# A change to a kernel

A Trainium2 kernel in raw Bass. Each change is traced through the code before it is run; then its result is given, and at the end why.

## The inputs

From the reference program:

~~~python
kernel_name = 'mk_gps_d1_gnn_r32_65b0d6'
~~~

The reference program's inputs, by name, type and shape:

~~~text
x: float32 [3125, 256]
src: int32 [53125]
dst: int32 [53125]
edge_weight: float32 [53125]
L0_gnn_W: float32 [256, 256]
L0_gnn_b: float32 [256]
L0_mix_Wqkv: float32 [768, 256]
L0_mix_ln1_g: float32 [256]
L0_mix_ln1_b: float32 [256]
L0_mix_W1: float32 [256, 256]
L0_mix_b1: float32 [256]
L0_mix_W2: float32 [256, 256]
L0_mix_b2: float32 [256]
L0_mix_ln2_g: float32 [256]
L0_mix_ln2_b: float32 [256]
L0_ffn_Wr: float32 [256, 8]
L0_ffn_br: float32 [8]
L0_ffn_W1: float32 [8, 256, 512]
L0_ffn_b1: float32 [8, 512]
L0_ffn_W2: float32 [8, 512, 256]
L0_ffn_b2: float32 [8, 256]
L0_ffn_gamma: float32 [256]
L0_ffn_beta: float32 [256]
~~~

## The kernel

This version passes the check below. Parts that the changes do not touch are left out, as marked.

~~~python
import concourse.bass as bass
from concourse import mybir
from contextlib import ExitStack, contextmanager
def gps_layer_program(nc, x, row, col, weight, gnn_wT, gnn_b, qkv_wT, ln1_g, ln1_b, mix_w1T, mix_b1,
                      mix_w2T, mix_b2, ln2_g, ln2_b, router_w, router_b, exp_w1, exp_b1, exp_w2, exp_b2,
                      ffn_g, ffn_b, out, xg_dram):
    f32, bf16, i32, u32 = mybir.dt.float32, mybir.dt.bfloat16, mybir.dt.int32, mybir.dt.uint32
    f32r = mybir.dt.float32r
    ALU, ACT, AX = mybir.AluOpType, mybir.ActivationFunctionType, mybir.AxisListType
    P = 128
    N, C = out.shape
    TILES = x.shape[0] // P
    PAIRS = TILES // 2
    LAST = N - (TILES - 1) * P
    H, HD = 8, C // 8
    HH = H // 2
    CC = C // P
    EPS_ATTN, EPS_LN = 1e-6, 1e-5
    NE, FF = exp_w1.shape[0], exp_w1.shape[2]
    FJ = FF // P
    TOPK = 2
    CAPACITY = float(-(-N * 5 // (4 * NE)))
    EK = row.shape[1]
    GC = 13
# ... lines 25 to 27 left out
    HAND = 6
    HANDS = 3
    RC = HANDS * HAND
    ROUNDS = 2 * PAIRS
    COLS = -(-(EK + TILES - 1) // HAND) * HAND
# ... lines 33 to 39 left out
    EARLY = PAIRS // 2
    assert NBLK == PAIRS and NBLK % 2 == 0 and NH == 8
    ctx = ExitStack()
    with ctx:
        def sb(name, shape, dt=f32):
            return scope.enter_context(nc.sbuf_tensor(name, shape, dt))
        def sem(name):
            return ctx.enter_context(nc.semaphore(name))
        scope = ctx
        X = sb("X", [P, TILES * C])
        XN = sb("XN", [P, TILES * C])
        XS = sb("XS", [P, 2, C])
        ST = sb("ST", [P, TILES * 6])
        MV = sb("MV", [P, TILES, 2])
        SD = sb("SD", [P, TILES])
        RS = sb("RS", [P, TILES])
        NM = sb("NM", [P, TILES])
# ... lines 57 to 59 left out
        eps_ln = sb("eps_ln", [P, 1])
        ident = sb("ident", [P, P])
        iota = sb("iota", [P, P])
        iota_c = sb("iota_c", [P, COLS])
        ones = sb("ones", [P, P])
# ... lines 65 to 67 left out
        zeros = sb("zeros", [P, P])
        RW = sb("RW", [P, CC, NE])
        RB = sb("RB", [1, NE])
        mhalf = sb("mhalf", [P, 1])
# ... lines 72 to 173 left out
        HS = sb("HS", [P, CC, 2, P])
        scope.close()
        scope = ctx
        QH = sb("QH", [P, CC, TILES * P], f32r)
# ... lines 178 to 183 stand in the diff
        W1H = sb("W1H", [P, TOPK, CC, FF], f32r)
        W1L = sb("W1L", [P, TOPK, CC, FF], f32r)
        W2H = sb("W2H", [P, NH, C], f32r)
        W2L = sb("W2L", [P, NH, C], f32r)
        FB1 = sb("FB1", [P, TOPK, FJ])
        FB2 = sb("FB2", [P, TOPK, C])
# ... lines 190 to 192 left out
        YN = sb("YN", [P, 2, C])
        YO = sb("YO", [P, 2, C])
        ST3 = sb("ST3", [P, 2, 6])
        MV3 = sb("MV3", [P, 2, 2])
# ... lines 197 to 203 stand in the diff
        scope = ctx
        HFH = sb("HFH", [P, 2, NH, BLK], f32r)
        HFL = sb("HFL", [P, 2, NH, BLK], f32r)
        bank = [ctx.enter_context(nc.psum_tensor(f"bank{n}", [P, 512], f32)) for n in range(8)]
# ... lines 208 to 278 left out
        hs_ready = sem("hs_ready")
        y_done = [sem(f"y_done{s}") for s in range(2)]
        y_used = [sem(f"y_used{s}") for s in range(2)]
        var2 = sem("var2")
# ... lines 283 to 295 stand in the diff
        mean_col = sem("mean_col")
        logits_done = sem("logits_done")
        r_shift = sem("r_shift")
        r_exp = sem("r_exp")
# ... lines 300 to 303 left out
        down_in = sem("down_in")
        w2_scaled = sem("w2_scaled")
        up_done = sem("up_done")
        gelu_done = sem("gelu_done")
# ... lines 308 to 314 stand in the diff
        v3_ready = sem("v3_ready")
        rs3_ready = sem("rs3_ready")
# ... lines 317 to 322 stand in the diff
        def toks(t, n=P):
            return bass.ds(t * P, n)
        def first_of(i):
            return isinstance(i, int) and i == 0
        def per_chunk(m, i, s, n):
            return m[:, bass.ds((4 * i + s) * GC, GC)].rearrange("p (k o) -> p k o", o=1).to_broadcast([P, GC, n])
        def per_row(n):
            return iota[:, 0:n].rearrange("p (o m) -> p o m", o=1).to_broadcast([P, GC, n])
        class Chain:
            def __init__(self, eng, s):
                self.eng, self.s, self.n, self.local = eng, s, 0, 0
            def mark(self, ins):
                ins.then_inc(self.s, 1)
                self.n = self.n + 1
                self.local += 1
            def settle(self):
                self.eng.wait_ge(self.s, self.n)
            def link(self, ins):
                self.mark(ins)
                self.settle()
            @contextmanager
            def loop(self, trips, per, first=0):
                base = self.n
                with self.eng.Fori(first, first + trips) as i:
# ... lines 347 to 351 left out
        def _(sp):
# ... lines 353 to 355 left out
            sp.dma_start(X[:, :].rearrange("p (t c) -> p t c", c=C),
# ... lines 357 to 363 left out
            for dst, src in ((B2R, mix_b2), (L2G, ln2_g), (L2B, ln2_b),
                             (FG, ffn_g), (FB, ffn_b), (GNB[:, :], gnn_b)):
                sp.dma_start(dst, src.to_broadcast([P, C])).then_inc(w_in, 16)
# ... lines 367 to 380 left out
            for e in range(TOPK):
                v = sp.value_load(RI[0:1, e:e + 1], min_val=0, max_val=NE - 1)
                sp.dma_start(FW1[:, e, :, :], exp_w1[bass.ds(v, 1), :, :].rearrange("e (c p) f -> p (e c) f", p=P)).then_inc(up_in, 16)
                sp.dma_start(FB1[:, e, :], exp_b1[bass.ds(v, 1), :, :].rearrange("e p j -> p (e j)")).then_inc(up_in, 16)
                chosen.append(v)
            for e, v in enumerate(chosen):
                sp.dma_start(FW2[:, e * FJ:(e + 1) * FJ, :], exp_w2[bass.ds(v, 1), :, :].rearrange("e (j p) d -> p (e j) d", p=P)).then_inc(down_in, 16)
                sp.dma_start(FB2[:, e, :], exp_b2[bass.ds(v, 1), :].to_broadcast([P, C])).then_inc(down_in, 16)
            def store_out(b, s, rows=P):
                sp.wait_ge(yo_ready[s], b + 1)
                sp.dma_start(out[bass.ds((2 * b + s) * P, rows), :], YO[0:rows, s, :]).then_inc(out_done[s], 16)
# ... lines 392 to 398 left out
        def _(pool):
# ... lines 400 to 431 left out
            pool.tensor_copy(iota_c[:, :], iota_i[:, :]).then_inc(pool_const, 1)
            def keep_xn(i, slots):
                for s in slots:
                    pool.wait_ge(xs_ready[s], i + 1)
                    pool.tensor_copy(XN[:, tile(2 * i + s)], XS[:, s, :]).then_inc(xn_kept[s], 1)
            with pool.Fori(0, PAIRS) as i:
# ... lines 438 to 442 left out
            chain.link(pool.tensor_tensor(L2B, L2B, GNB[:, :], ALU.add))
            with pool.Fori(0, TILES) as t:
                pool.tensor_tensor(X[:, tile(t)], X[:, tile(t)], L2B, ALU.add).then_inc(x_biased, 1)
            def columns_and_rows(i):
                for s in range(4):
# ... lines 448 to 450 left out
                    pool.tensor_tensor(AS[:, s, :, LC:2 * LC], LH[:, s, :, :], per_chunk(EPC, i, s, LC), ALU.mult).then_inc(ap_ready, 1)
            columns_and_rows(0)
            with pool.Fori(1, NG // 4) as i:
                columns_and_rows(i)
            GATHERED = 16 * HAND
            def stage(r, h):
# ... lines 457 to 460 left out
                pool.tensor_copy(IDXS[:, h, :], SIX[:, bass.ds(r * RC + h * HAND, HAND)]
                                 ).then_inc(idx_first if first else idx_staged[h], 1 if first else GATHERED)
            def gather(r, h):
# ... lines 464 to 469 left out
                for k in range(HAND):
                    pool.indirect_dma_start(RING[:, h * HAND + k, :], None, xg_dram,
                                            bass.IndirectOffsetOnAxis(ap=IDXS[:, h, k:k + 1], axis=0)
# ... lines 473 to 480 left out
            with pool.Fori(1, ROUNDS) as r:
                for h in range(HANDS):
                    stage(r, h)
                    gather(r, h)
# ... lines 485 to 498 stand in the diff
            def rstd3(n, s):
# ... lines 500 to 507 stand in the diff
                for s in range(2):
                    residuals(2 * b + (s + 2))
                    rstd3(2 * b + s, s)
# ... lines 511 to 515 left out
        def _(act):
            act.wait_ge(pool_const, 1)
            act.wait_ge(aggr_done, 1)
            act.activation(SD[:, :], MV[:, :, 1], ACT.Sqrt, bias=eps_ln[:, 0:1]).then_inc(std_ready, 1)
            act.wait_ge(rstd_ready, 1)
            def normalise(i, s):
                act.wait_ge(tp_done[s], i)
                act.wait_ge(xn_kept[s], i)
                act.activation(XS[:, s, :], X[:, tile(2 * i + s)], ACT.Identity, bias=NM[:, bass.ds(2 * i + s, 1)],
                               scale=RS[:, bass.ds(2 * i + s, 1)]).then_inc(xs_ready[s], 1)
            def xg_evacuate(h, q, s):
                act.wait_ge(g_done[s], 2 * h + (q + 1))
                act.wait_ge(xg_out[q], h * 16)
                act.copy(XGS[:, q, s, :], bank[1 + s][:, 0:C]).then_inc(xg_evac[s], 1)
            def xg_tiles(i, slots, following, before=None):
                for s in slots:
                    act.wait_ge(tp_done[s], i + 1)
                    act.wait_ge(g_done[s], i)
                    act.copy(XT[:, :, s, :], bank[3 * s][:, 0:C].rearrange("p (c n) -> p c n", n=P)).then_inc(xt_ready[s], 1)
                    if before:
                        xg_evacuate(*before, s)
                    if s in following:
# ... lines 538 to 541 left out
            with act.Fori(0, PAIRS // 2 - 1) as h:
# ... lines 543 to 550 left out
            def lanes(i, s):
# ... lines 552 to 557 left out
                act.activation(OI[:, s, :, :], LD[:, :, :], ACT.Relu, scale=-1.0, bias=ones[:, 0:1]).then_inc(oi_ready[s], 1)
# ... lines 559 to 579 left out
            def loop_a(i, slots):
                for s in slots:
                    act.wait_ge(a_tp[s], i)
                    act.copy(XS[:, s, :], XN[:, tile(2 * i + s)]).then_inc(a_xs[s], 1)
                for s in slots:
                    act.wait_ge(a_tp[s], i + 1)
                    act.wait_ge(q_done, i)
                    act.copy(XT[:, :, s, :], bank[s][:, 0:C].rearrange("p (c n) -> p c n", n=P)).then_inc(a_xt[s], 1)
                for s in slots:
                    act.wait_ge(kv_done[s], i + 1)
                    act.wait_ge(ks_ready[s], i)
                    act.activation(NK[:, s, :], bank[2 + s][:, 0:C], ACT.Relu, scale=-1.0).then_inc(nk_ready[s], 1)
                    act.activation(KR[:, s, :], bank[2 + s][:, 0:C], ACT.Relu)
                    act.wait_ge(kvacc_done[s], i)
                    act.copy(VX[:, s, :, 0:P], bank[2 + s][:, C:2 * C].rearrange("p (c n) -> p c n", n=P)).then_inc(vx_ready[s], 1)
                    act.wait_ge(nk_ready[s], i + 1)
                    act.activation(EXK[:, s, :], NK[:, s, :], ACT.Exp, scale=-1.0).then_inc(ek_ready[s], 1)
# ... lines 597 to 600 left out
                act.activation(NQ[:, :, 0:n], q, ACT.Relu, scale=-1.0).then_inc(nq_ready, 1)
                act.activation(QR[:, :, 0:n], q, ACT.Relu)
                act.wait_ge(nq_ready, i + 1)
                act.activation(EQ[:, :, 0:n], NQ[:, :, 0:n], ACT.Exp, scale=-1.0).then_inc(eq_ready, 1)
# ... lines 605 to 607 left out
            def b_query(i, slots):
                for s in slots:
                    act.wait_ge(t_done[s], i)
                    act.wait_ge(qt_ready, PAIRS + 1)
                    act.copy(QS[:, s, :, :], QT[:, :, toks(2 * i + s)]).then_inc(qs_ready[s], 1)
            def b_std(i, slots, m, var, sd):
                act.wait_ge(var, i + 1)
                act.activation(SD2[:, m, 0:len(slots)], MV2[:, m, 0:len(slots), 1], ACT.Sqrt, bias=eps_ln[:, 0:1]).then_inc(sd, 1)
            def b_normalise(i, slots):
                act.wait_ge(nm1, i + 1)
                act.wait_ge(x1tp, i)
                for s in slots:
                    act.activation(XS[:, s, :], TX[:, s, :], ACT.Identity, bias=NM2[:, s:s + 1],
                                   scale=RS2[:, 0, s:s + 1]).then_inc(x1_ready[s], 1)
            def b_hidden(i, slots):
# ... lines 623 to 626 left out
                turned = bank[0][:, 0:len(slots) * C].rearrange("p (s c n) -> p s c n", n=P, c=CC)
                for c in range(CC):
                    act.activation(XT[:, c, 0:len(slots), :], turned[:, :, c, :], ACT.Identity,
                                   bias=L1B[:, c:c + 1], scale=L1G[:, c:c + 1]).then_inc(x1t, 1)
                act.wait_ge(h_done, i + 1)
                for c in range(CC):
                    ins = act.activation(HS[:, c, 0:len(slots), :],
                                         bank[5][:, c * 2 * P:c * 2 * P + n].rearrange("p (s n) -> p s n", n=P),
                                         ACT.Gelu, bias=B1C[:, c:c + 1])
# ... lines 636 to 645 left out
            with act.Fori(2, PAIRS - 1) as i:
# ... lines 647 to 655 left out
            b_hidden(PAIRS - 1, (0, 1))
            b_std(PAIRS - 2, (0, 1), 1, var2, sd2)
            b_std(PAIRS, (0,), 0, var1, sd1)
            b_std(PAIRS - 1, (0, 1), 1, var2, sd2)
# ... lines 660 to 696 stand in the diff
                    act.wait_ge(up_done, b * NH + (n + 1))
                    if not first_of(b) or n >= UPS:
                        act.wait_ge(hl_ready, b * NH + (n + 1 - UPS))
                    if n == 0 and not (isinstance(b, int) and b < 2):
                        act.wait_ge(down_done[0], b - 1)
                        act.wait_ge(down_done[1], b - 1)
                    for into in (HF[:, s, 0:width], HFH[:, par, n, 0:width]):
                        ins = act.activation(into, bank[s][:, 0:width], ACT.Gelu, bias=FB1[:, n // FJ, n % FJ:n % FJ + 1])
# ... lines 705 to 707 left out
            with act.Fori(1, NBLK // 2) as j:
# ... lines 709 to 712 left out
        def _(dve):
            chain = Chain(dve, dve_step)
            V = nc.vector
            def bcast(ap, shape):
                return ap.to_broadcast(shape)
# ... lines 718 to 733 stand in the diff
                V.bn_stats(ST[:, bass.ds(t * 6, 6)], X[:, tile(t)]).then_inc(done, 1)
            def statistics(tiles, done):
                with dve.Fori(0, tiles // UN) as n:
                    for m in range(UN):
                        tile_statistics(n * UN + m, done)
# ... lines 739 to 744 left out
            chain.link(V.tensor_tensor(TMPI[:, :], EPCI[:, :], ELO[:, :], ALU.bitwise_or))
            chain.link(V.tensor_copy(EPC[:, :], TMPI[:, :]))
            dve.wait_ge(iota_ready, 1)
            with chain.loop(TILES // UN, UN) as n:
                for m in range(UN):
                    b = n * UN + m
                    chain.mark(V.tensor_scalar(OH[:, bass.ds(b, 1), :].rearrange("p a k -> p (a k)"), EBF[:, :],
                                               iota[:, bass.ds(b, 1)], None, ALU.is_equal))
            dve.wait_ge(x_in, 16)
            statistics(TILES, stats_done)
            dve.wait_ge(stats_done, TILES)
            mean_and_variance().then_inc(aggr_done, 1)
            chain.settle()
            dve.wait_ge(pool_const, 1)
            def running_counts(b):
                V.tensor_tensor_scan(SC[:, bass.ds(b, 1), :].rearrange("p a k -> p (a k)"), RESTART[:, :],
                                     OH[:, bass.ds(b, 1), :].rearrange("p a k -> p (a k)"), 0.0,
                                     ALU.mult, ALU.add).then_inc(counted, 1)
            for b in range(UN - 2):
                running_counts(b)
            dve.wait_ge(std_ready, 1)
            chain.link(V.reciprocal(RS[:, :], SD[:, :]))
            V.scalar_tensor_tensor(out=NM[:, :], in0=MV[:, :, 0], scalar=-1.0, in1=RS[:, :],
                                   op0=ALU.mult, op1=ALU.mult).then_inc(rstd_ready, 1)
            for b in range(UN - 2, UN):
                running_counts(b)
            with dve.Fori(1, TILES // UN) as n:
                for m in range(UN):
                    running_counts(n * UN + m)
# ... lines 774 to 776 left out
            chain.link(V.tensor_copy(CNT[:, HB:TILES, :], bank[5][:, 0:(TILES - HB) * NG].rearrange("p (b g) -> p b g", g=NG)))
            flat = lambda m: m[:, :, :].rearrange("p a b -> p (a b)")
            gb = lambda m: m[:, :, :].rearrange("p b g -> p g b")
            chain.link(V.tensor_tensor_scan(flat(Q1), flat(RSB), flat(CNT), 0.0, ALU.mult, ALU.add))
# ... lines 781 to 809 left out
            V.tensor_scalar(flat(TAB1), flat(LOFF), float(P), None, ALU.mult).then_inc(tables_ready, 1)
            V.tensor_scalar(CMP[:, :], iota_c[:, :], CBP[:, 0:1], None, ALU.is_ge).then_inc(bid_cmp, 1)
# ... lines 812 to 828 left out
            V.tensor_scalar(BID[0:1, ROUNDS, 0:COLS - whole], bank[6][0:1, whole:COLS],
                            -1.0, float(C), ALU.add, ALU.mult).then_inc(bid_ready, 1)
            dve.wait_ge(bid_ready, 1)
            def slot_rank(g):
                at = lambda s: bass.ds((2 * g + s) * GC, GC)
                so_far = chain.n
                for s in range(2):
                    dve.wait_ge(rank_done[s], g + 1)
                    dve.wait_ge(dve_step, so_far - 1 + s)
                    V.tensor_tensor(PRD[:, s, :, :], bank[4 + s][:, 0:TILES * GC].rearrange("p (b k) -> p b k", k=GC),
                                    OH[:, :, at(s)], ALU.mult).then_inc(rank_read[s], 1)
# ... lines 840 to 853 left out
            def pair_operands(i, j):
# ... lines 855 to 866 left out
                for s in pair:
                    dve.wait_ge(lh_ready, 4 * i + (s + 1))
                    V.tensor_tensor(AS[:, s, :, 0:LC], LH[:, s, :, :], per_chunk(EW, i, s, LC), ALU.mult).then_inc(as_ready, 1)
                dve.wait_ge(placed[j], i)
                V.tensor_scalar(OJ[:, j, :], iota_c[:, :], JPAIR[:, bass.ds(2 * i + j, 1)], None, ALU.is_equal).then_inc(oj_ready[j], 1)
# ... lines 872 to 892 left out
            def select(r, h, k):
                at = bass.ds(r * RC + (h * HAND + k), 1)
                V.tensor_scalar(SEL[:, k, :], iota[:, :], SLO[:, at], SW[:, at], ALU.is_equal, ALU.mult).then_inc(sel_ready[k % 2], 1)
            def add(base, r, h, k):
# ... lines 897 to 900 left out
                V.tensor_tensor(xt, bank[6 + s][:, 0:C], xt, ALU.add).then_inc(x_added[s], 1)
# ... lines 902 to 909 left out
            def a_feature(i, slots):
                for s in slots:
                    dve.wait_ge(ek_ready[s], i + 1)
                    dve.wait_ge(kvacc_done[s], i)
                    V.tensor_tensor(KS[:, s, :], KR[:, s, :], EXK[:, s, :], ALU.add).then_inc(ks_ready[s], 1)
                n = len(slots) * P
                dve.wait_ge(eq_ready, i + 1)
                V.tensor_tensor(QT[:, :, toks(2 * i, n)], QR[:, :, 0:n], EQ[:, :, 0:n], ALU.add).then_inc(qt_ready, 1)
# ... lines 918 to 927 left out
            for c in range(CC):
                ins = V.tensor_tensor(KVM[:, c, :], bank[4][:, c * VE:(c + 1) * VE], hmask[:, :], ALU.mult)
# ... lines 930 to 960 left out
            def b_x1(i, slots):
# ... lines 962 to 964 left out
                V.scalar_tensor_tensor(out=NM2[:, 0:n], in0=MV2[:, 0, 0:n, 0], scalar=-1.0, in1=RS2[:, 0, 0:n],
                                       op0=ALU.mult, op1=ALU.mult).then_inc(nm1, 1)
            def b_out(i, slots):
# ... lines 968 to 972 left out
                for s in slots:
                    V.scalar_tensor_tensor(out=TN[:, s, :], in0=bank[3 + s][:, 0:C], scalar=MV2[:, 1, s, 0:1],
                                           in1=L2G, op0=ALU.subtract, op1=ALU.mult).then_inc(y_used[s], 1)
            def b_update(i, slots, r, h, k):
                n = len(slots)
                dve.wait_ge(sd2, i + 1)
                chain.link(V.reciprocal(RS2[:, 1, 0:n], SD2[:, 1, 0:n]))
                for s in range(2):
                    dve.wait_ge(x_added[s], nth(r, h, k + 1 - s))
                for s in slots:
                    dve.wait_ge(y_used[s], i + 1)
                    xt = X[:, tile(2 * i + s)]
                    chain.mark(V.scalar_tensor_tensor(out=xt, in0=TN[:, s, :], scalar=RS2[:, 1, s:s + 1], in1=xt,
                                                      op0=ALU.mult, op1=ALU.add))
# ... lines 987 to 1010 left out
            b_update(PAIRS - 2, (0, 1), ROUNDS, 0, HAND)
            b_attend(PAIRS, (0,))
            b_out(PAIRS - 1, (0, 1))
# ... lines 1014 to 1036 stand in the diff
            V.tensor_copy(MEAN[:, :], bank[4][:, 0:CC]).then_inc(mean_col, 1)
            dve.wait_ge(logits_done, 1)
            chain.link(V.tensor_tensor(R[0:1, 0, :], bank[5][0:1, 0:NE], RB[:, :], ALU.add))
# ... lines 1040 to 1045 stand in the diff
                return V.tensor_scalar(dst, R[0:1, 11, 0:width], R[0:1, 1, 2:3], None, ALU.mult)
            chain.link(softmax(R[0:1, 0, :], R[0:1, 2, :], NE, 1))
            chain.link(V.tensor_scalar(R[0:1, 3, :], R[0:1, 2, :], float(N), 1.0, ALU.mult, ALU.max))
            chain.link(V.reciprocal(R[0:1, 4, :], R[0:1, 3, :]))
            chain.link(V.tensor_scalar(R[0:1, 5, :], R[0:1, 4, :], CAPACITY, 1.0, ALU.mult, ALU.min))
            chain.link(V.tensor_tensor(R[0:1, 6, :], R[0:1, 2, :], R[0:1, 5, :], ALU.mult))
            chain.link(softmax(R[0:1, 6, :], R[0:1, 7, :], NE, 2))
# ... lines 1053 to 1058 stand in the diff
            dve.wait_ge(wb_done, 1)
            chain.link(V.tensor_copy(WB[:, :], bank[6][:, 0:TOPK]))
            dve.wait_ge(down_in, 16 * 2 * TOPK)
            chain.link(V.tensor_scalar(B2C[:, :], FB2[:, 0, :], WB[:, 0:1], None, ALU.mult))
            V.scalar_tensor_tensor(out=B2C[:, :], in0=FB2[:, 1, :], scalar=WB[:, 1:2], in1=B2C[:, :],
                                   op0=ALU.mult, op1=ALU.add).then_inc(b2_ready, 1)
            for e in range(TOPK):
                chain.mark(V.tensor_scalar(FW2[:, e * FJ:(e + 1) * FJ, :], FW2[:, e * FJ:(e + 1) * FJ, :], WB[:, e:e + 1], None, ALU.mult))
            chain.settle()
            chain.link(V.tensor_copy(W2H[:, :, :], FW2[:, :, :]))
            V.tensor_tensor(W2L[:, :, :], FW2[:, :, :], W2H[:, :, :].bitcast(f32), ALU.subtract).then_inc(w2_scaled, 1)
            def split_hidden(b, par, ns, width=BLK):
                for n in ns:
                    s = n % UPS
                    dve.wait_ge(gelu_done, b * NH + (n + 1))
                    V.tensor_tensor(HFL[:, par, n, 0:width], HF[:, s, 0:width], HFH[:, par, n, 0:width].bitcast(f32),
                                    ALU.subtract).then_inc(hl_ready, 1)
            def out_statistics(b, s):
                dve.wait_ge(down_done[s], b + 1)
                dve.wait_ge(res_ready, 4 * b + 2 * (s + 1))
                V.tensor_tensor(Y[:, s, :], bank[4 + s][:, 0:C], XN[:, tile(2 * b + s)], ALU.add).then_inc(y_read[s], 1)
# ... lines 1080 to 1082 left out
                chain.link(V.bn_aggr(MV3[:, s, :], ST3[:, s, :]))
                V.tensor_scalar(VE3[:, s:s + 1], MV3[:, s, 1:2], EPS_LN, None, ALU.add).then_inc(v3_ready, 1)
            def out_norm(b, s):
                chain.mark(V.scalar_tensor_tensor(out=YN[:, s, :], in0=Y[:, s, :], scalar=MV3[:, s, 0:1], in1=FG,
                                                  op0=ALU.subtract, op1=ALU.mult))
# ... lines 1088 to 1090 left out
                V.scalar_tensor_tensor(out=YO[:, s, :], in0=YN[:, s, :], scalar=RS3[:, s:s + 1], in1=X[:, tile(2 * b + s)],
                                       op0=ALU.mult, op1=ALU.add).then_inc(yo_ready[s], 1)
            def out_step(b, par, before=True, width=BLK):
                split_hidden(b + 1, par, range(0, 4), width)
# ... lines 1095 to 1097 left out
                split_hidden(b + 1, par, range(4, 8), width)
# ... lines 1099 to 1110 left out
        def _(pe):
            T = nc.tensor
            pe.wait_ge(gw_in, 16)
            pe.wait_ge(pool_const, 1)
            def transpose_tile(into, src):
                for c in range(CC):
                    ins = T.transpose(into[:, c * P:(c + 1) * P], src[:, c * P:(c + 1) * P], ident[:, :])
                return ins
            def transpose_xn(i, s):
                pe.wait_ge(xs_ready[s], i + 1)
                pe.wait_ge(xt_ready[s], i)
                transpose_tile(bank[3 * s], XS[:, s, :]).then_inc(tp_done[s], 1)
# ... lines 1123 to 1140 left out
            T.matmul(bank[5][:, 0:(TILES - HB) * NG], onesb[:, :], last_k[:, HB:TILES, :], start=True, stop=True).then_inc(totals_done, 1)
# ... lines 1142 to 1146 left out
            T.matmul(bank[6][0:1, 0:COLS], ones[0:TILES, 0:1], CMP[0:TILES, :], start=True, stop=True).then_inc(bid_sum, 1)
            pe.wait_ge(tables_ready, 1)
            def rank(g, s):
                G = 2 * g + s
                pe.wait_ge(rank_read[s], g)
                at = bass.ds(G * GC, GC)
# ... lines 1153 to 1157 left out
                T.matmul(ps, row0[:, :], tab(TAB1), start=False, stop=True).then_inc(rank_done[s], 1)
# ... lines 1159 to 1172 left out
            def place(i, j):
# ... lines 1174 to 1176 left out
                T.matmul(bank[7][:, 0:COLS], GSP[:, j, :], OJ[:, j, :], start=False, stop=False, skip_group_check=True).then_inc(placed[j], 1)
# ... lines 1178 to 1190 left out
            T.matmul(bank[7][:, 0:COLS], zeros[:, :], iota_c[:, :], start=False, stop=True).then_inc(table_done, 1)
            def hand(r, h, ks=range(HAND)):
                for k in ks:
# ... lines 1194 to 1199 left out
                    T.matmul(bank[6 + s][:, 0:C], SEL[:, k, :], RING[:, h * HAND + k, :], start=True, stop=True).then_inc(chunk_mm[s], 1)
# ... lines 1201 to 1203 left out
            def a_transpose(i, slots):
                for s in slots:
                    pe.wait_ge(a_xs[s], i + 1)
                    pe.wait_ge(a_xt[s], i)
                    transpose_tile(bank[s], XS[:, s, :]).then_inc(a_tp[s], 1)
# ... lines 1209 to 1242 left out
            T.matmul(bank[4][:, 0:CC * VE], zeros[:, :], iota_c[:, 0:CC * VE], start=False, stop=True).then_inc(kv_summed, 1)
# ... lines 1244 to 1252 left out
            def b_transpose(i, slots):
                pe.wait_ge(x1t, i * CC)
                for s in slots:
                    pe.wait_ge(x1_ready[s], i + 1)
                    ins = transpose_tile(bank[0][:, s * C:(s + 1) * C], XS[:, s, :])
                ins.then_inc(x1tp, 1)
            def b_hidden(i, slots):
# ... lines 1260 to 1262 left out
                for h in range(CC):
                    for c in range(CC):
                        ins = T.matmul(bank[5][:, h * 2 * P:h * 2 * P + n], W1[:, c, h * P:(h + 1) * P],
                                       XT[:, c, 0:len(slots), :], start=(c == 0), stop=(c == CC - 1))
                ins.then_inc(h_done, 1)
            def b_project(i, slots):
                pe.wait_ge(hs_ready, i * CC + CC)
                for s in slots:
                    pe.wait_ge(y_used[s], i)
                    for h in range(CC):
                        T.matmul(bank[3 + s][:, 0:C], HS[:, h, s, :], W2[:, h, :], start=(h == 0), stop=False)
                    for c in range(CC):
                        T.matmul(bank[3 + s][:, c * P:(c + 1) * P], XT[:, c, s, :], ident[:, :], start=False, stop=False, skip_group_check=True)
                    T.matmul(bank[3 + s][:, 0:C], ones[0:1, :], B2R[0:1, :], start=False, stop=True).then_inc(y_done[s], 1)
# ... lines 1277 to 1281 left out
            def b_step(i, following):
# ... lines 1283 to 1286 left out
                b_attend(i + 1, following)
# ... lines 1288 to 1291 left out
            with pe.Fori(1, PAIRS - 1) as i:
                b_step(i, (0, 1))
            b_step(PAIRS - 1, (0,))
            hand(ROUNDS, 0)
            b_project(PAIRS - 1, (0, 1))
            hand(ROUNDS, 1, range(0, 2))
            b_transpose(PAIRS, (0,))
# ... lines 1299 to 1322 stand in the diff
            ins.then_inc(mean_turned, 1)
            pe.wait_ge(mean_col, 1)
# ... lines 1325 to 1338 stand in the diff
                    ins = T.matmul(into, left, right, start=(m == 0), stop=(m == len(terms) - 1))
                return ins
            def up(b, n, width):
# ... lines 1342 to 1349 stand in the diff
                                                   for c in range(CC)]).then_inc(up_done, 1)
            def down(b, par, u):
                if u == 0:
                    pe.wait_ge(hl_ready, b * NH + NH)
                pe.wait_ge(y_read[u], b)
                rows = slice(u * P, (u + 1) * P)
                products(bank[4 + u][:, 0:C], [(HFH[:, par, n, rows], HFL[:, par, n, rows], W2H[:, n, :], W2L[:, n, :])
                                               for n in range(NH)]).then_inc(down_done[u], 1)
            def block_step(b, par, width=BLK):
                for u in range(2):
                    for n in range(u * NH // 2, (u + 1) * NH // 2):
                        up(b + 1, n, width)
# ... lines 1362 to 1365 left out
            with pe.Fori(0, NBLK // 2 - 1) as j:
# ... lines 1367 to 1371 left out
def kernel(**inputs):
# ... lines 1373 to 1382 left out
    def edges(a):
        flat = _np.zeros(128 * chunks, a.dtype)
        flat[:n_edges] = a
        return flat.reshape(128, chunks)
    xp = _np.zeros((tiles * 128, c), x.dtype)
# ... lines 1388 to 1391 left out
    colv = lambda name: get(name).reshape(-1, 128).T
    laid = {
        "x": xp, "row": edges(get("src")), "col": edges(get("dst")), "weight": edges(get("edge_weight")),
        "gnn_wT": get("L0_gnn_W").T, "gnn_b": rowv("L0_gnn_b"), "qkv_wT": get("L0_mix_Wqkv").T,
        "ln1_g": colv("L0_mix_ln1_g"), "ln1_b": colv("L0_mix_ln1_b"), "mix_w1T": get("L0_mix_W1").T,
# ... lines 1397 to 1414 left out
~~~

## The check

Each version is built for the chip and then run in the instruction-level simulator with its race detector on. The run must end, and the outputs must be finite and agree with the reference within bounds. A version can fail by a data race, a semaphore race, a deadlock, NaN or inf, wrong values, a read of memory that it has not written, or a refusal by the build. The simulator fills memory that was never written with NaN and refuses most reads of bytes that still belong to an earlier tile. The race detector takes semaphore waits and drains, with what follows from them, as order. Queue order serves between TensorE's matmuls and transposes, except in the row-tile case below; on another engine it does not order a compute instruction's write after an earlier compute instruction's read, whatever the distance. It also counts as data races, when nothing orders them, two engines on one PSUM bank and 32-partition quadrant, reads included; two matmuls from different row tiles of one tiling mode into one bank and quadrant; and two Pool instructions in which different Q7 cores both read or both write the same 16 partitions, the cores being counted from each operand's start partition. A wait on an engine's compute instruction covers its earlier compute instructions. Most reads of SBUF or PSUM bytes last written under another tensor's name are refused, padding included.

## Change 1, to the kernel above

~~~diff
--- before.py
+++ after.py
@@ -178,6 +178,7 @@
         QL = sb("QL", [P, CC, TILES * P], f32r)
         MEANR = sb("MEANR", [1, C])
         MEAN = sb("MEAN", [P, CC])
+        NMS = sb("NMS", [P, 1])
         R = sb("R", [1, 12, NE])
         RI = sb("RI", [1, NE], u32)
         WB = sb("WB", [P, TOPK])
@@ -197,7 +198,6 @@
         VE3 = sb("VE3", [P, 2])
         RS3 = sb("RS3", [P, 2])
         scope = ctx.enter_context(ExitStack())
-        QF = sb("QF", [P, CC, TILES * P])
         FW1 = sb("FW1", [P, TOPK, CC, FF])
         FW2 = sb("FW2", [P, NH, C])
         scope.close()
@@ -283,13 +283,14 @@
         sd2 = sem("sd2")
         b_done = sem("b_done")
         f_stats = sem("f_stats")
-        f_aggr = sem("f_aggr")
-        f_sd = sem("f_sd")
+        f_var = sem("f_var")
+        f_rs = sem("f_rs")
         f_rstd = sem("f_rstd")
-        f_xs = [sem(f"f_xs{s}") for s in range(2)]
         f_xn = sem("f_xn")
-        f_tp = [sem(f"f_tp{s}") for s in range(2)]
-        f_xt = [sem(f"f_xt{s}") for s in range(2)]
+        f_tp = sem("f_tp")
+        f_qh = sem("f_qh")
+        f_ql = sem("f_ql")
+        nm_summed = sem("nm_summed")
         mean_done = sem("mean_done")
         mean_ready = sem("mean_ready")
         mean_turned = sem("mean_turned")
@@ -308,7 +309,6 @@
         hl_ready = sem("hl_ready")
         down_done = [sem(f"down_done{s}") for s in range(2)]
         y_read = [sem(f"y_read{s}") for s in range(2)]
-        q_split = sem("q_split")
         w1_split = sem("w1_split")
         b2_ready = sem("b2_ready")
         res_ready = sem("res_ready")
@@ -317,6 +317,13 @@
         yo_ready = [sem(f"yo_ready{s}") for s in range(2)]
         out_done = [sem(f"out_done{s}") for s in range(2)]
         WEIGHTS_IN = 16 * 14
+        BATCHES = ((0, 10), (10, 20), (20, TILES))
+        FBANK = (0, 1, 2, 7)
+        FDEEP = len(FBANK)
+        ROUTER_AT = (11, 13, 15)
+        LOW_BEFORE = (4, 8, 11, 14)
+        def batch_of(t):
+            return next(n for n, (lo, hi) in enumerate(BATCHES) if lo <= t < hi)
         block = ctx.enter_context(nc.Block())
         def tile(t):
             return bass.ds(t * C, C)
@@ -485,14 +492,9 @@
             for h in range(TAIL):
                 stage(ROUNDS, h)
                 gather(ROUNDS, h)
-            def split_input(i, slots):
-                for s in slots:
-                    pool.wait_ge(f_xt[s], i + 1)
-                at = toks(2 * i, len(slots) * P)
-                pool.tensor_tensor(QL[:, :, at], QF[:, :, at], QH[:, :, at].bitcast(f32), ALU.subtract).then_inc(q_split, 1)
-            with pool.Fori(0, PAIRS) as i:
-                split_input(i, (0, 1))
-            split_input(PAIRS, (0,))
+            for n, (lo, hi) in enumerate(BATCHES):
+                pool.wait_ge(f_var, n + 1)
+                pool.tensor_tensor(RS[:, lo:hi], MV[:, lo:hi, 1], mhalf[:, 0:1].to_broadcast([P, hi - lo]), ALU.pow).then_inc(f_rs, 1)
             def residuals(t):
                 pool.tensor_tensor(XN[:, tile(t)], XN[:, tile(t)], B2C[:, :], ALU.add).then_inc(res_ready, 1)
                 pool.tensor_tensor(X[:, tile(t)], X[:, tile(t)], FB, ALU.add).then_inc(res_ready, 1)
@@ -500,8 +502,9 @@
                 pool.wait_ge(v3_ready, n + 1)
                 pool.tensor_tensor(RS3[:, s:s + 1], VE3[:, s:s + 1], mhalf[:, :], ALU.pow).then_inc(rs3_ready, 1)
             pool.wait_ge(b2_ready, 1)
-            for s in range(2):
-                pool.wait_ge(f_xs[s], PAIRS + (s == 0))
+            pool.wait_ge(mean_done, 1)
+            pool.wait_ge(f_xn, TILES)
+            pool.wait_ge(f_tp, TILES)
             residuals(0)
             residuals(1)
             with pool.Fori(0, PAIRS - 1) as b:
@@ -660,37 +663,28 @@
             b_normalise(PAIRS, (0,))
             b_hidden(PAIRS, (0,))
             b_std(PAIRS, (0,), 1, var2, sd2)
-            act.wait_ge(f_aggr, 1)
-            act.activation(SD[:, :], MV[:, :, 1], ACT.Sqrt, bias=eps_ln[:, 0:1]).then_inc(f_sd, 1)
-            act.wait_ge(f_rstd, 1)
-            def ffn_normalise(i, s):
-                act.wait_ge(f_tp[s], i)
-                act.activation(XS[:, s, :], X[:, tile(2 * i + s)], ACT.Identity, bias=NM[:, bass.ds(2 * i + s, 1)],
-                               scale=RS[:, bass.ds(2 * i + s, 1)]).then_inc(f_xs[s], 1)
-            def ffn_tiles(i, slots, following):
-                for s in slots:
-                    act.wait_ge(f_tp[s], i + 1)
-                    turned = bank[s][:, 0:C].rearrange("p (c n) -> p c n", n=P)
-                    act.copy(QH[:, :, toks(2 * i + s)], turned)
-                    act.copy(QF[:, :, toks(2 * i + s)], turned).then_inc(f_xt[s], 1)
-                    if s in following:
-                        ffn_normalise(i + 1, s)
-            ffn_normalise(0, 0)
-            ffn_normalise(0, 1)
-            with act.Fori(0, EARLY) as i:
-                ffn_tiles(i, (0, 1), (0, 1))
-            for n, width in enumerate((NE, NE, TOPK)):
+            def ffn_normalise(t):
+                act.wait_ge(f_rstd, batch_of(t) + 1)
+                act.activation(XN[:, tile(t)], X[:, tile(t)], ACT.Identity, bias=NM[:, t:t + 1],
+                               scale=RS[:, t:t + 1]).then_inc(f_xn, 1)
+            def ffn_high(t):
+                act.wait_ge(f_tp, t + 1)
+                act.copy(QH[:, :, toks(t)], bank[FBANK[t % FDEEP]][:, 0:C].rearrange("p (c n) -> p c n", n=P)
+                         ).then_inc(f_qh, 1)
+            def router_exp(n, width):
                 act.wait_ge(r_shift, n + 1)
                 act.activation(R[0:1, 11, 0:width], R[0:1, 10, 0:width], ACT.Exp).then_inc(r_exp, 1)
-                if n < 2:
-                    ffn_tiles(EARLY + n, (0, 1), (0, 1))
-            with act.Fori(EARLY + 2, PAIRS - 1) as i:
-                ffn_tiles(i, (0, 1), (0, 1))
-            ffn_tiles(PAIRS - 1, (0, 1), (0,))
-            ffn_tiles(PAIRS, (0,), ())
+            for t in range(FDEEP):
+                ffn_normalise(t)
+            for t in range(TILES):
+                ffn_high(t)
+                if t + FDEEP < TILES:
+                    ffn_normalise(t + FDEEP)
+                if t in ROUTER_AT:
+                    n = ROUTER_AT.index(t)
+                    router_exp(n, (NE, NE, TOPK)[n])
             act.wait_ge(up_in, 16 * 2 * TOPK)
             act.wait_ge(w1_split, 1)
-            act.wait_ge(q_split, PAIRS + 1)
             def hidden(b, par, width=BLK):
                 for n in range(NH):
                     s = n % UPS
@@ -718,16 +712,17 @@
             def settle_for_aggr():
                 chain.settle()
                 V.memset(carrier[0:1, 0:1], 0.0)
-            def mean_and_variance():
-                st = ST[:, :].rearrange("p (t k) -> p k t", k=6)
-                chain.mark(V.tensor_tensor(SD[:, :], st[:, 1, :], st[:, 4, :], ALU.add))
-                chain.mark(V.tensor_tensor(RS[:, :], st[:, 1, :], st[:, 4, :], ALU.subtract))
-                chain.mark(V.tensor_tensor(NM[:, :], st[:, 2, :], st[:, 5, :], ALU.add))
+            def mean_and_variance(lo=0, hi=TILES, eps=0.0):
+                st = ST[:, :].rearrange("p (t k) -> p k t", k=6)[:, :, lo:hi]
+                sd, rs, nm = SD[:, lo:hi], RS[:, lo:hi], NM[:, lo:hi]
+                chain.mark(V.tensor_tensor(sd, st[:, 1, :], st[:, 4, :], ALU.add))
+                chain.mark(V.tensor_tensor(rs, st[:, 1, :], st[:, 4, :], ALU.subtract))
+                chain.mark(V.scalar_tensor_tensor(out=nm, in0=st[:, 2, :], scalar=C * eps, in1=st[:, 5, :], op0=ALU.add, op1=ALU.add))
                 chain.settle()
-                chain.mark(V.tensor_scalar(MV[:, :, 0], SD[:, :], 0.5, None, ALU.mult))
-                chain.mark(V.scalar_tensor_tensor(out=RS[:, :], in0=RS[:, :], scalar=0.25, in1=RS[:, :], op0=ALU.mult, op1=ALU.mult))
+                chain.mark(V.tensor_scalar(MV[:, lo:hi, 0], sd, 0.5, None, ALU.mult))
+                chain.mark(V.scalar_tensor_tensor(out=rs, in0=rs, scalar=0.25, in1=rs, op0=ALU.mult, op1=ALU.mult))
                 chain.settle()
-                return V.scalar_tensor_tensor(out=MV[:, :, 1], in0=NM[:, :], scalar=1.0 / C, in1=RS[:, :], op0=ALU.mult, op1=ALU.add)
+                return V.scalar_tensor_tensor(out=MV[:, lo:hi, 1], in0=nm, scalar=1.0 / C, in1=rs, op0=ALU.mult, op1=ALU.add)
             UN = 5
             assert TILES % UN == 0
             def tile_statistics(t, done):
@@ -1014,23 +1009,43 @@
             b_x1(PAIRS, (0,))
             hand(base, ROUNDS, 1, final=True)
             b_update(PAIRS - 1, (0, 1), ROUNDS, 1, HAND)
-            statistics(TILES - UN, f_stats)
+            def batch_variance(n):
+                lo, hi = BATCHES[n]
+                dve.wait_ge(f_stats, hi)
+                mean_and_variance(lo, hi, EPS_LN).then_inc(f_var, 1)
+            def batch_rstd(n):
+                lo, hi = BATCHES[n]
+                dve.wait_ge(f_rs, n + 1)
+                V.scalar_tensor_tensor(out=NM[:, lo:hi], in0=MV[:, lo:hi, 0], scalar=-1.0, in1=RS[:, lo:hi],
+                                       op0=ALU.mult, op1=ALU.mult).then_inc(f_rstd, 1)
+            def low_part(t):
+                dve.wait_ge(f_qh, t + 1)
+                V.tensor_tensor(QL[:, :, toks(t)], bank[FBANK[t % FDEEP]][:, 0:C].rearrange("p (c n) -> p c n", n=P),
+                                QH[:, :, toks(t)].bitcast(f32), ALU.subtract).then_inc(f_ql, 1)
+            low_done = 0
+            def low_parts(upto):
+                nonlocal low_done
+                for t in range(low_done, upto):
+                    low_part(t)
+                low_done = max(low_done, upto)
+            for t in range(*BATCHES[0]):
+                tile_statistics(t, f_stats)
+            batch_variance(0)
             b_out(PAIRS, (0,))
-            for t in range(TILES - UN, TILES - 1):
+            batch_rstd(0)
+            for t in range(*BATCHES[1]):
                 tile_statistics(t, f_stats)
+            batch_variance(1)
             b_update(PAIRS, (0,), ROUNDS, 1, HAND)
-            tile_statistics(TILES - 1, f_stats)
-            dve.wait_ge(f_stats, TILES)
-            mean_and_variance().then_inc(f_aggr, 1)
-            dve.wait_ge(f_sd, 1)
-            chain.link(V.reciprocal(RS[:, :], SD[:, :]))
-            V.scalar_tensor_tensor(out=NM[:, :], in0=MV[:, :, 0], scalar=-1.0, in1=RS[:, :],
-                                   op0=ALU.mult, op1=ALU.mult).then_inc(f_rstd, 1)
-            with dve.Fori(0, TILES // UN) as n:
-                for m in range(UN):
-                    t = n * UN + m
-                    V.tensor_scalar(XN[:, tile(t)], X[:, tile(t)], MV[:, bass.ds(t, 1), 0], RS[:, bass.ds(t, 1)],
-                                    ALU.subtract, ALU.mult).then_inc(f_xn, 1)
+            for t in range(*BATCHES[2]):
+                tile_statistics(t, f_stats)
+            batch_rstd(1)
+            batch_variance(2)
+            low_parts(2)
+            batch_rstd(2)
+            dve.wait_ge(f_rstd, len(BATCHES))
+            V.tensor_reduce(NMS[:, :], NM[:, 0:TILES - 1], AX.X, ALU.add).then_inc(nm_summed, 1)
+            low_parts(LOW_BEFORE[0])
             dve.wait_ge(mean_done, 1)
             V.tensor_scalar(MEANR[:, :], bank[3][0:1, 0:C], 1.0 / N, None, ALU.mult).then_inc(mean_ready, 1)
             dve.wait_ge(mean_turned, 1)
@@ -1040,6 +1055,7 @@
             def softmax(src, dst, width, n):
                 chain.link(V.tensor_reduce(R[0:1, 1, 0:1], src, AX.X, ALU.max))
                 V.tensor_scalar(R[0:1, 10, 0:width], src, R[0:1, 1, 0:1], None, ALU.subtract).then_inc(r_shift, 1)
+                low_parts(LOW_BEFORE[n])
                 dve.wait_ge(r_exp, n)
                 chain.link(V.tensor_reduce(R[0:1, 1, 1:2], R[0:1, 11, 0:width], AX.X, ALU.add))
                 chain.link(V.reciprocal(R[0:1, 1, 2:3], R[0:1, 1, 1:2]))
@@ -1053,6 +1069,7 @@
             chain.link(V.max(R[0:1, 8, :], R[0:1, 7, :]))
             V.max_index(RI[0:1, :], R[0:1, 8, :], R[0:1, 7, :]).then_inc(topi_ready, 1)
             softmax(R[0:1, 8, 0:TOPK], R[0:1, 9, 0:TOPK], TOPK, 3).then_inc(topw_ready, 1)
+            low_parts(TILES)
             dve.wait_ge(up_in, 16 * 2 * TOPK)
             chain.link(V.tensor_copy(W1H[:, :, :, :], FW1[:, :, :, :]))
             V.tensor_tensor(W1L[:, :, :, :], FW1[:, :, :, :], W1H[:, :, :, :].bitcast(f32), ALU.subtract).then_inc(w1_split, 1)
@@ -1299,24 +1316,28 @@
             hand(ROUNDS, 1, range(2, 6))
             b_hidden(PAIRS, (0,))
             b_project(PAIRS, (0,))
-            pe.wait_ge(f_rstd, 1)
-            T.matmul(bank[3][0:1, 0:C], zeros[:, 0:1], iota_c[:, 0:C], start=True, stop=False)
-            def ffn_transpose(i, slots):
-                for s in slots:
-                    pe.wait_ge(f_xs[s], i + 1)
-                    pe.wait_ge(f_xt[s], i)
-                    transpose_tile(bank[s], XS[:, s, :]).then_inc(f_tp[s], 1)
-            def ffn_sum(i, slots, rows=P):
-                for s in slots:
-                    pe.wait_ge(f_xn, 2 * i + (s + 1))
-                    T.matmul(bank[3][0:1, 0:C], ones[0:rows, 0:1], XN[0:rows, tile(2 * i + s)],
-                             start=False, stop=False, skip_group_check=True)
-            with pe.Fori(0, EARLY) as i:
-                ffn_transpose(i, (0, 1))
-                ffn_sum(2 * i, (0, 1))
-                ffn_sum(2 * i + 1, (0, 1))
-            ffn_sum(PAIRS, (0,), LAST)
-            T.matmul(bank[3][0:1, 0:C], zeros[:, 0:1], iota_c[:, 0:C], start=False, stop=True).then_inc(mean_done, 1)
+            def ffn_transpose(t):
+                pe.wait_ge(f_xn, t + 1)
+                if t >= FDEEP:
+                    pe.wait_ge(f_ql, t - FDEEP + 1)
+                transpose_tile(bank[FBANK[t % FDEEP]], XN[:, tile(t)]).then_inc(f_tp, 1)
+            def scaled_sum(n):
+                lo, hi = BATCHES[n]
+                pe.wait_ge(f_rstd, n + 1)
+                for t in range(lo, hi):
+                    rows = P if t < TILES - 1 else LAST
+                    T.matmul(bank[3][0:1, 0:C], RS[0:rows, t:t + 1], X[0:rows, tile(t)], start=(t == 0), stop=False)
+            scaled_sum(0)
+            for t in range(4):
+                ffn_transpose(t)
+            scaled_sum(1)
+            scaled_sum(2)
+            pe.wait_ge(nm_summed, 1)
+            T.matmul(bank[3][0:1, 0:C], NMS[:, :], ones[:, 0:1].to_broadcast([P, C]), start=False, stop=False)
+            ins = T.matmul(bank[3][0:1, 0:C], NM[0:LAST, TILES - 1:TILES], ones[0:LAST, 0:1].to_broadcast([LAST, C]), start=False, stop=True)
+            ins.then_inc(mean_done, 1)
+            for t in range(4, 8):
+                ffn_transpose(t)
             pe.wait_ge(mean_ready, 1)
             for c in range(CC):
                 ins = T.matmul(bank[4][:, c:c + 1], MEANR[0:1, c * P:(c + 1) * P], ones[0:1, 0:1], start=True, stop=True)
@@ -1325,14 +1346,12 @@
             for c in range(CC):
                 ins = T.matmul(bank[5][0:1, 0:NE], MEAN[:, c:c + 1], RW[:, c, :], start=(c == 0), stop=(c == CC - 1))
             ins.then_inc(logits_done, 1)
-            with pe.Fori(EARLY, PAIRS) as i:
-                ffn_transpose(i, (0, 1))
-            ffn_transpose(PAIRS, (0,))
+            for t in range(8, TILES):
+                ffn_transpose(t)
             pe.wait_ge(topw_ready, 1)
             T.matmul(bank[6][:, 0:TOPK], ones[0:1, :], R[0:1, 9, 0:TOPK], start=True, stop=True).then_inc(wb_done, 1)
             pe.wait_ge(w1_split, 1)
-            for s in range(2):
-                pe.wait_ge(f_xt[s], PAIRS + (s == 0))
+            pe.wait_ge(f_ql, TILES)
             def products(into, pairs):
                 terms = [term for lh, ll, rh, rl in pairs for term in ((ll, rh), (lh, rl), (lh, rh))]
                 for m, (left, right) in enumerate(terms):
@@ -1342,8 +1361,6 @@
                 s = n % UPS
                 e, j = divmod(n, FJ)
                 f, at = slice(j * P, (j + 1) * P), bass.ds(b * BLK, width)
-                if n == 0:
-                    pe.wait_ge(q_split, b + 1)
                 if not first_of(b) or n >= UPS:
                     pe.wait_ge(gelu_done, b * NH + (n + 1 - UPS))
                 products(bank[s][:, 0:width], [(W1H[:, e, c, f], W1L[:, e, c, f], QH[:, c, at], QL[:, c, at])
~~~

### Trace

1. Hunks in order.
- NMS [P,1] is added, QF is removed.
- f_aggr, f_sd, f_xs, f_xt and q_split go; f_var, f_rs, f_qh, f_ql, nm_summed and a single f_tp come.
- Constants: BATCHES, FBANK = (0,1,2,7), ROUTER_AT = (11,13,15), LOW_BEFORE = (4,8,11,14).
- Pool: split_input is replaced by a pow into RS; residuals wait on mean_done, f_xn, f_tp.
- ACT: normalises into XN, copies banks 0, 1, 2, 7 into QH, router exps after tiles 11, 13, 15.
- DVE: mean_and_variance per batch with eps; low_part writes QL; NMS reduce; low_parts inside softmax.
- PE: transposes read XN; the mean is summed from RS, X, NMS and NM into bank[3]; a wait on f_ql replaces f_xt and q_split.

2. Sizes. The code handles PAIRS pairs plus one tile, asserts `TILES % UN == 0` with UN = 5 and an even NBLK = PAIRS, and BATCHES needs TILES above 20. TILES = 25 and PAIRS = 12 fit. Batches are 0-9, 10-19, 20-24; tile 24 = 2·PAIRS.

3. Can the router and the transposes block each other? PE issues `scaled_sum(0)`, transposes 0-3, the other sums, mean_done, transposes 4-7, then waits for mean_ready.
- Transposes 4-7 need f_ql 1..4. DVE runs `low_parts(2)` and `low_parts(LOW_BEFORE[0])` = 4 before `dve.wait_ge(mean_done, 1)`.
- `low_parts(2)` stands before `batch_rstd(2)` and needs f_qh 2, hence transposes 0-1, which PE issues before `scaled_sum(1)` and which need only f_xn 2 from batch 0.
- ACT normalises tile t+4 after high(t): tile 10 needs f_rstd 2, tile 20 needs f_rstd 3, both raised before the router.
- Softmax 1: r_shift 1, then low_parts(8) needs f_qh 8. r_exp 1 comes after high(11), so transpose 11 needs f_ql 8, which is just supplied.
- Softmax 2: low_parts(11); exp after high(13), transpose 13 needs f_ql 10.
- Softmax 3: low_parts(14) needs high(13), already done; exp after high(15), transpose 15 needs f_ql 12.
- `low_parts(TILES)` then feeds transposes up to 24, which needs f_ql 21. No cycle forms.

4. Ring banks in steady state. Transpose t waits `f_ql, t - FDEEP + 1`, the DVE read of tile t-4 in the same bank. That read waited `f_qh, t + 1`, so the ACT copy, the DVE read and the next PE write come in turn on each bank.
First use: bank 0 was last read by ACT b_hidden(PAIRS), ahead of ffn_normalise, so f_xn covers it. DVE's earlier readers stand before batch_rstd(0), which f_xn follows through f_rstd. Bank 7's matmuls belong to the early phase; its readers are in lines left out.

5. Bank 3 gets a new first writer: `T.matmul(bank[3][0:1, 0:C], RS[0:rows, t:t + 1], X[0:rows, tile(t)], start=(t == 0), stop=False)`. Its previous user is b_project(PAIRS, (0,)), read by DVE in `b_out(PAIRS, (0,))`. DVE places b_out before `batch_rstd(0)`, and PE waits `f_rstd, n + 1`. A wait on an engine's compute instruction covers its earlier compute instructions, so the read is finished. Only t = 0 carries start, and besides these only the NMS and NM matmuls, both with start=False, write bank 3 until mean_done; logits and mean go to banks 5 and 4.

6. Are the X tiles final when their statistics are taken? Tiles 22-23 come from `b_update(PAIRS - 1, ...)`, before batch 0. Tile 24 comes from `b_update(PAIRS, (0,), ROUNDS, 1, HAND)`, before batch 2. Both orders are kept. The passing code already ran statistics over tiles 0-19 directly after the same b_update. Batch 2 starts at tile 20 and reaches tile 24 last. The tail of b_update is left out, and the old code read tile 24 directly after it, which needs a settle there. PE and ACT read X behind f_rstd, a later DVE instruction.

7. RS, NM, MV hand-over per batch.
- `dve.wait_ge(f_stats, hi)` counts 10, 20, 25, matching the bn_stats issued.
- Pool overwrites `RS[:, lo:hi]` after `f_var, n + 1`, which rides on the last DVE reader of rs.
- batch_rstd waits f_rs, which follows f_var, so its write of NM follows the read of nm and its read of MV sees finished data.
- The three pows write disjoint columns, each core on its own partitions; in the printed lines, the old RS, NM and SD readers lie in the first phase.
- `dve.wait_ge(f_rstd, len(BATCHES))` precedes the NMS reduce, and PE waits nm_summed before reading NMS and `NM[0:LAST, TILES - 1:TILES]`.

8. XN is now written by ACT. Its earlier readers are ACT's own loop_a copies, completed through `pe.wait_ge(a_xs[s], i + 1)` and returned to ACT through a_tp. Any reader in the left-out DVE lines of phase B precedes batch_rstd(0), which ACT waits for. QH and QL reuse the closed scope's bytes: the first QH write now comes earlier relative to DVE's b_update(PAIRS), which reads TN. The declarations of that scope are left out, so the overlap cannot be placed. Does b_update(PAIRS) precede high(0)? f_qh's writer waits only for f_rstd 1, raised before it. If QH covers TN or RS2, the order is missing; the printed lines do not decide this.

9. Removed waits.
- Pool's residuals write XN and X. X is read by PE (mean_done) and ACT (f_xn 25); XN by the transposes (f_tp 25). DVE's bn_stats are covered by b2_ready.
- `up` writes banks from 0 and reads QH, QL: `pe.wait_ge(f_ql, TILES)` covers all of them.
- ACT's lost q_split wait guarded HFH over QF's bytes. QF is gone; HFH overlays FW1 and FW2. ACT's gelu follows up_done and w1_split, which covers FW1; FW2 is read until w2_scaled, and lines 705-707 with the gelu call sites are left out. With QF's 25,600 bytes gone FW2 starts lower, nearer HFH. With NH = 8, FW1 holds 2·CC·FF floats, 8192 bytes at C = 256, FF = 512 per CC pair, that is 8192·... corrected: 2·2·512·4 = 8192 bytes; HFH holds 2·8·256·4 = 16384 bytes if BLK = 2P. FW2 (8·256·4 = 8192 bytes) then lies at offset 8192-16384, under HFH[:, 1] , assuming HFH starts where the closed scope started.

10. Follow that overlap. Before, HFH and part of HFL lay over QF, HFL's tail over FW1; FW2 began at 33,792, past the 32,768 bytes of both. Now HFH par 0 covers FW1 and par 1 covers FW2. Block 0 writes par 0, behind w1_split. Block 1 writes par 1: hidden(1, n) waits `hl_ready, b * NH + (n + 1 - UPS)`. hl_ready comes from split_hidden, which DVE issues after the w2_scaled instruction. For b = 1, n = 0 the count is 9 - UPS, at least 1, so the last FW2 reader and the down_in wait are covered. The suspicion closes there.

11. Operands and values. Pool pow with mhalf is SBUF only; the zero-step `to_broadcast` is used elsewhere on Pool. For a zero-step moving operand on TensorE the Trainium skill does not say. low_part has one PSUM input. The sum is Σ RS·X + Σ NM = Σ XN, with tile 24 cut to LAST rows in both parts. Variance gains C·eps/C = eps; the first call keeps eps = 0.

12. Weighing. No fault follows from the printed lines. The riskiest new access is the gelu write of HFH over FW2, closed by the hl_ready wait; the early QH write and the broadcast matmul operand remain open. The forecast is a pass.

Verdict before the run: it passes the check (chance of passing: 62 in 100).

### Result

The version passed the check. It also gave the right result on a Trainium2 chip.

## Why change 1 passed

A near version deadlocked:

~~~text
DeadlockException: Deadlock detected!
simulate(): machine quiescent with 33 timeline(s) still parked — deadlock:
  core 0 I-110: parked on SemWait { wait: SyncWait { sync_type: semaphore, id: 229, ant_name: Some("topi_ready"), wait_mode: sem_ge_imm, wait_value: Some(1), wait_reg: None }, receive_overhead_ns: 0 }
  core 0 I-1341: parked on SemWait { wait: SyncWait { sync_type: semaphore, id: 218, ant_name: Some("f_tp"), wait_mode: sem_ge_imm, wait_value: Some(15), wait_reg: None }, receive_overhead_ns: 8 }
[cut]
~~~

From that version to this one:

~~~diff
--- before.py
+++ after.py
@@ -321,6 +321,6 @@
         FBANK = (0, 1, 2, 7)
         FDEEP = len(FBANK)
-        ROUTER_AT = (14, 16, 18)
-        LOW_BEFORE = (8, 10, 12, 14)
+        ROUTER_AT = (11, 13, 15)
+        LOW_BEFORE = (4, 8, 11, 14)
         def batch_of(t):
             return next(n for n, (lo, hi) in enumerate(BATCHES) if lo <= t < hi)
@@ -1340,16 +1340,12 @@
                 ffn_transpose(t)
             pe.wait_ge(mean_ready, 1)
-            for t in range(8, 10):
-                ffn_transpose(t)
             for c in range(CC):
                 ins = T.matmul(bank[4][:, c:c + 1], MEANR[0:1, c * P:(c + 1) * P], ones[0:1, 0:1], start=True, stop=True)
             ins.then_inc(mean_turned, 1)
-            for t in range(10, 12):
-                ffn_transpose(t)
             pe.wait_ge(mean_col, 1)
             for c in range(CC):
                 ins = T.matmul(bank[5][0:1, 0:NE], MEAN[:, c:c + 1], RW[:, c, :], start=(c == 0), stop=(c == CC - 1))
             ins.then_inc(logits_done, 1)
-            for t in range(12, TILES):
+            for t in range(8, TILES):
                 ffn_transpose(t)
             pe.wait_ge(topw_ready, 1)
~~~

The place most likely to break is the three-engine ring around the router. Each `router_exp` on ACT stands behind `ffn_high(t)`, which waits `f_tp, t + 1`. Transpose t waits `f_ql, t - FDEEP + 1`, and DVE stops supplying f_ql while it waits for r_exp. The rule comes from the code: for exp n, counted from 0, `ROUTER_AT[n] - 3` must not exceed `LOW_BEFORE[n + 1]`. Here 11, 13, 15 need 8, 10, 12, and `low_parts(LOW_BEFORE[n])` supplies 8, 11, 14. The first exp has no slack.

In the near version the first exp follows tile 14. `ffn_high(14)` waits for f_tp 15, the wait the message shows at I-1341. Transpose 14 needs f_ql 11, but the first softmax issues low parts only up to 10 and then waits `dve.wait_ge(r_exp, n)`. DVE waits on ACT, ACT on PE, PE on DVE. The PE and DVE lines of the message are cut, so those two links are read from the code. topi_ready is raised by DVE after the second softmax, so I-110 is parked downstream of the cycle. The near pairs 16/12 and 18/14 break the same rule (13 and 15 needed; not run).

The trace in hindsight. Step 3 decided it: its counts 8, 10, 12 against 8, 11, 14 recount correctly, and the near deadlock confirms that place as the risk. Step 9 wrote "8192 bytes at C = 256, FF = 512 per CC pair", which is false as worded: 8192 bytes is all of FW1, 2·2·512·4. Steps 2, 9 and 10 rested on inferred sizes (TILES, C, BLK) and a guessed start for HFH; steps 4, 6 and 8 on left-out lines. Step 4 was also false about bank 7: PE's `hand` writes `bank[6 + s]`, bank 7 for s = 1, up to `hand(ROUNDS, 1, range(2, 6))` just before this phase, and a reader is printed, DVE's `add`, which raises `x_added[s]`. DVE's last `hand(base, ROUNDS, 1, final=True)` stands before `batch_rstd(0)`, so transpose 3 follows it through f_rstd and f_xn. The pass settles the early QH write for the race detector. The build and the chip run settle the broadcast moving operand for this kernel.

To carry over. When a change interleaves a serial cross-engine chain with a bank ring whose slots one of those engines frees, list every blocking wait of the chain. At each, compare the ring count the awaited engine needs with the count issued before that wait.
